# A change to a kernel

A Trainium2 kernel in raw Bass. Each change is traced through the code before it is run; then its result is given, and at the end why.

## The reference

~~~python
import numpy as np
import jax
import jax.numpy as jnp
def _softmax(x, axis=-1):
    return jax.nn.softmax(x, axis=axis)
def _gelu(x):
    return jax.nn.gelu(x, approximate=True)
def _silu(x):
    return jax.nn.silu(x)
def _sigmoid(x):
    return jax.nn.sigmoid(x)
def _layernorm(x, axis=-1, eps=1e-05):
    m = jnp.mean(x, axis=axis, keepdims=True)
    v = jnp.var(x, axis=axis, keepdims=True)
    return (x - m) / jnp.sqrt(v + eps)
def _scatter_add(tgt, idx, src, axis=0):
    return tgt.at[idx].add(src)
def _segment_sum(src, seg, n):
    return jax.ops.segment_sum(src, seg, n)
kernel_name = 'mk_seq_preln_d1_jaxref_r4_c6da50'
def setup_inputs(seed: int=0):
    np.random.seed(seed)
    _w = jnp.asarray
    def _L0_attn_setup():
        import jax, jax.numpy as jnp
        import numpy as np
        B, T, D = (4, 1024, 256)
        HD = 64
        H = D // HD
        C = 64
        key = jax.random.key(seed)
        k1, k2, k3 = jax.random.split(key, 3)
        out = jax.random.normal(k1, (B, T, D), jnp.float32)
        W_write = jax.random.normal(k2, (D, D), jnp.float32) * 0.03
        W_read = jax.random.normal(k3, (D, D), jnp.float32) * 0.03
        decay = jnp.full((H,), 4.6, jnp.float32)
        log_alpha = jnp.log(jnp.full((H,), 0.03, jnp.float32))
        return {'out': out, 'W_write': W_write, 'W_read': W_read, 'decay': decay, 'log_alpha': log_alpha}
    _L0_attn_in = _L0_attn_setup()
    def _L0_ffn_setup():
        import jax, jax.numpy as jnp
        import numpy as np
        NUM_EXPERTS = 8
        TOP_K = 2
        key = jax.random.key(seed)
        ks = jax.random.split(key, 6)
        B, S, D, F = (2, 512, 256, 1024)
        E = NUM_EXPERTS
        sd = 1.0 / np.sqrt(D)
        sf = 1.0 / np.sqrt(F)
        return {'x': jax.random.normal(ks[0], (B, S, D), dtype=jnp.float32), 'gate_w': jax.random.normal(ks[1], (E, D), dtype=jnp.float32) * sd, 'w1': jax.random.uniform(ks[2], (F, E, D), dtype=jnp.float32, minval=-sd, maxval=sd), 'b1': jax.random.uniform(ks[3], (E, F), dtype=jnp.float32, minval=-sd, maxval=sd), 'w2': jax.random.uniform(ks[4], (D, E, F), dtype=jnp.float32, minval=-sf, maxval=sf), 'b2': jax.random.uniform(ks[5], (E, D), dtype=jnp.float32, minval=-sf, maxval=sf)}
    _L0_ffn_in = _L0_ffn_setup()
    _d = {'L0_attn_out': _L0_attn_in['out'], 'L0_attn_W_write': _L0_attn_in['W_write'], 'L0_attn_W_read': _L0_attn_in['W_read'], 'L0_attn_decay': _L0_attn_in['decay'], 'L0_attn_log_alpha': _L0_attn_in['log_alpha'], 'L0_ffn_gate_w': _L0_ffn_in['gate_w'], 'L0_ffn_w1': _L0_ffn_in['w1'], 'L0_ffn_b1': _L0_ffn_in['b1'], 'L0_ffn_w2': _L0_ffn_in['w2'], 'L0_ffn_b2': _L0_ffn_in['b2']}
    _x0 = _d['L0_attn_out']
    _d['L0_attn_out'] = jax.random.normal(jax.random.fold_in(jax.random.key(seed), 1), (2, 2048, 256), dtype=_x0.dtype)
    del _x0
    return _d
def reference(L0_attn_out, L0_attn_W_write, L0_attn_W_read, L0_attn_decay, L0_attn_log_alpha, L0_ffn_gate_w, L0_ffn_w1, L0_ffn_b1, L0_ffn_w2, L0_ffn_b2):
    def _L0_attn_ref(out, W_write, W_read, decay, log_alpha):
        import jax, jax.numpy as jnp
        import numpy as np
        B, T, D = (4, 1024, 256)
        HD = 64
        H = D // HD
        C = 64
        Bb, Tt, Dd = out.shape
        d, Hh, Cc = (HD, D // HD, C)
        out32 = out.astype(jnp.float32)
        gamma = jax.nn.sigmoid(decay)
        log_gamma = jnp.log(gamma)
        v = (out32 @ W_write.T).reshape(Bb, Tt, Hh, d).transpose(0, 2, 1, 3)
        rk = out32.reshape(Bb, Tt, Hh, d).transpose(0, 2, 1, 3)
        wk = jnp.pad(rk[:, :, :-1], ((0, 0), (0, 0), (1, 0), (0, 0)))
        BH = Bb * Hh
        gamma_bh = jnp.tile(gamma, Bb)
        log_gamma_bh = jnp.tile(log_gamma, Bb)
        nC = Tt // Cc
        v_ch = v.reshape(BH, nC, Cc, d).transpose(1, 0, 2, 3)
        rk_ch = rk.reshape(BH, nC, Cc, d).transpose(1, 0, 2, 3)
        wk_ch = wk.reshape(BH, nC, Cc, d).transpose(1, 0, 2, 3)
        p = jnp.arange(Cc)
        diffs = jnp.clip(p[:, None] - 1 - p[None, :], 0)
        causal = p[:, None] > p[None, :]
        M = jnp.exp(diffs[None].astype(jnp.float32) * log_gamma_bh[:, None, None]) * causal[None]
        g_p = gamma_bh[:, None] ** p[None, :].astype(jnp.float32)
        g_w = gamma_bh[:, None] ** (Cc - 1 - p)[None, :].astype(jnp.float32)
        g_C = gamma_bh ** Cc
        def scan_fn(W, chunk):
            rk_c, wk_c, v_c = chunk
            inter = jnp.einsum('bij,bcj->bci', W, rk_c) * g_p[:, :, None]
            S = jnp.einsum('bcd,bkd->bck', rk_c, wk_c)
            intra = jnp.einsum('bck,bkd->bcd', S * M, v_c)
            W_new = g_C[:, None, None] * W + jnp.einsum('bci,bcj->bij', v_c * g_w[:, :, None], wk_c)
            return (W_new, inter + intra)
        W0 = jnp.zeros((BH, d, d), jnp.float32)
        _, reads = jax.lax.scan(scan_fn, W0, (rk_ch, wk_ch, v_ch))
        reads = reads.transpose(1, 0, 2, 3).reshape(Bb, Hh, Tt, d)
        alpha = jnp.exp(log_alpha)[None, :, None, None]
        reads = (alpha * reads).transpose(0, 2, 1, 3).reshape(Bb, Tt, Dd)
        return out + (reads @ W_read.T).astype(out.dtype)
    def _L0_ffn_ref(x, gate_w, w1, b1, w2, b2):
        import jax, jax.numpy as jnp
        import numpy as np
        NUM_EXPERTS = 8
        TOP_K = 2
        logits = jnp.einsum('bsd,ed->bse', x, gate_w)
        probs = jax.nn.softmax(logits, axis=-1)
        topk_probs, topk_idx = jax.lax.top_k(probs, TOP_K)
        oh = jax.nn.one_hot(topk_idx, NUM_EXPERTS, dtype=x.dtype)
        h = jnp.einsum('bsd,fed,bske->bskf', x, w1, oh)
        h = h + jnp.take(b1, topk_idx, axis=0)
        h = jax.nn.gelu(h)
        y = jnp.einsum('bskf,def,bske->bskd', h, w2, oh)
        y = y + jnp.take(b2, topk_idx, axis=0)
        out = jnp.sum(y * topk_probs[..., None], axis=-2)
        return out
    x = L0_attn_out
    x = x + _L0_attn_ref(_layernorm(x, axis=-1), L0_attn_W_write, L0_attn_W_read, L0_attn_decay, L0_attn_log_alpha)
    x = x + _L0_ffn_ref(_layernorm(x, axis=-1), L0_ffn_gate_w, L0_ffn_w1, L0_ffn_b1, L0_ffn_w2, L0_ffn_b2)
    return x
_drawn_inputs = setup_inputs
def setup_inputs(seed=0):
    import zlib
    import numpy as np
    out = dict(_drawn_inputs(seed))
    spreads = {'L0_attn_decay': (4.599999904632568, 0.2), 'L0_attn_log_alpha': (-3.5065579414367676, 0.2)}
    factors = {'L0_ffn_b1': 8.0, 'L0_ffn_b2': 8.0}
    for name, (base, spread) in spreads.items():
        noise = np.random.default_rng([zlib.crc32(name.encode()), seed]).standard_normal(out[name].shape)
        drawn = base * np.exp(spread * noise) if base else spread * noise
        out[name] = jnp.asarray(drawn.astype(out[name].dtype))
    for name, factor in factors.items():
        out[name] = (out[name] * factor).astype(out[name].dtype)
    return out
~~~

## The kernel

This version passes the check below. Parts that the changes do not touch are left out, as marked.

~~~python
from contextlib import ExitStack
import numpy as np
import concourse.bass as bass
from concourse import mybir
F32 = mybir.dt.float32
F16 = mybir.dt.float16
BF16 = mybir.dt.bfloat16
I32 = mybir.dt.int32
U32 = mybir.dt.uint32
ALU = mybir.AluOpType
ACT = mybir.ActivationFunctionType
AX = mybir.AxisListType
P = 128
B, T, D = 2, 2048, 256
H, HD = 4, 64
E, F = 8, 1024
KD = D // P
MF = F // P
NCH = T // P
TOK = B * T
EPS = 1e-5
TILE = 256
SQ = 32
NQ = P // SQ
CAP = TILE + TOK
HALF = TILE // 2
NW = -(-(2 * TOK - E * (TILE - 1)) // TILE)
NN = (2 * TOK - NW * TILE + E * (HALF - 1)) // HALF
NT = NW + NN
ROW = D + E + 1
WSCALE = 64.0
PIECE = 1024
NPIECE = E * 4
EW = 4 * 2 * PIECE
HIGH_LOW = ((0, 0), (0, 1), (1, 0))
LAG = 5
ROWS = 4
NE = 4
NF = NW - NE
WIDE = [i < NE or i % 2 == 0 for i in range(NT)]
assert NF == NN and sum(WIDE) == NW
GROUP = [sum(4 if w else 2 for w in WIDE[:i]) for i in range(NT + 1)]
UNIT = [sum(2 if w else 1 for w in WIDE[:i]) for i in range(NT + 1)]
NG = GROUP[NT]
GROUP_TILE = [i for i in range(NT) for _ in range(GROUP[i], GROUP[i + 1])]
STARTS = {GROUP[i]: i for i in range(2, NT)}
UNIT_TILE = [i for i in range(NT) for _ in range(UNIT[i], UNIT[i + 1])]
CONST = {}
# ... lines 49 to 54 left out
NCONST = _at
# ... lines 56 to 78 left out
def build(nc, x, w_write, w_read, decay, log_alpha, gate_w, experts, b1, b2, const, out):
    with ExitStack() as ctx:
        def sb(name, shape, dt=F32):
            return ctx.enter_context(nc.sbuf_tensor(name, shape, dt))
        def sem(name):
            return ctx.enter_context(nc.semaphore(name))
        sent = nc.dram_tensor("sent_rows", (E * CAP, ROW), F32, kind="Internal").ap()
# ... lines 86 to 89 left out
        def const_of(name, rows=P):
            a, w = CONST[name]
            return consts[0:rows, a:a + w]
        ident = const_of("ident")
        before = const_of("before")
        ident16 = sb("ident16", [P, P], F16)
        before16 = sb("before16", [P, P], BF16)
        ones16 = sb("ones16", [P, P], BF16)
        proj16 = sb("proj16", [P, 2, 2, KD * D], F16)
        wwT16 = proj16[:, :, 0].rearrange("p h (k d) -> p h k d", k=KD)
        wrT16 = proj16[:, :, 1].rearrange("p h (k d) -> p h k d", k=KD)
        gateT = sb("gateT", [P, KD, E])
        gam = sb("gam", [P, H])
        lng = sb("lng", [P, H + KD])
        alphas = sb("alphas", [P, H + KD])
        decayM = sb("decayM", [P, 2, KD, P])
        decayQ = sb("decayQ", [P, KD, P])
        decayK = sb("decayK", [P, H])
        decayC = sb("decayC", [P, KD])
        b1T = sb("b1T", [P, E, MF])
        minus_half = sb("minus_half", [P, 1])
        warm = sb("warm", [P, 1])
        zcol = sb("zcol", [P, B * KD, 1])
        base = sb("base", [P, E])
        token_i = sb("token_i", [P, 2 * NCH], I32)
        pad = sb("pad", [P, 2, ROW])
        tab = sb("tab", [P, 4 * E + 9 * NF])
        cmp, cmp2, cmp3 = (sb(n, [P, E * TOK // HALF]) for n in ("cmp", "cmp2", "cmp3"))
        tab_i = sb("tab_i", [P, 2 * NT], I32)
        tile_row_i = tab_i[:, 0:NT]
        tile_exp_i = tab_i[:, NT:2 * NT]
        tile_in = sb("tile_in", [P, 8, E + 1])
        b1_cur = sb("b1_cur", [P, 2, MF])
        gate_cur = sb("gate_cur", [P, 8])
        tileT = sb("tileT", [P, KD * TILE])
        ARENA = 13144
        arena = sb("arena", [P, ARENA])
        at = [0]
# ... lines 128 to 138 left out
        scores = carve(2 * H * P).rearrange("p (b s k t) -> p b s k t", b=2, s=2, k=KD)
        state = carve(B * KD * HD).rearrange("p (b k i) -> p b k i", b=2, k=KD)
        end_early = at[0]
        res = carve(4 * 2 * D)
# ... lines 143 to 149 left out
        at[0] = 0
# ... lines 151 to 187 left out
        psum = ctx.enter_context(nc.psum_tensor("psum", [P, 8, 512], F32))
# ... lines 189 to 196 left out
        ps_state = psum[:, 6, 0:B * KD * HD].rearrange("p (b k i) -> p b k i", b=2, k=KD)
# ... lines 198 to 204 left out
        setup_act = sem("setup_act")
        setup_dve = sem("setup_dve")
# ... lines 207 to 212 left out
        S = {n: sem(n) for n in (
# ... lines 214 to 232 left out
        def active(n, lag):
            return 0 <= n - lag < NCH
        def reached(eng, name, n):
            if n >= 0:
                eng.wait_ge(S[name], n + 1)
# ... lines 238 to 243 left out
        def stage_one(step):
            for n in range(NCH + 2):
                step(n)
# ... lines 247 to 250 left out
        def res_of(n):
            a = (n % 4) * (B * D)
            return res[:, a:a + B * D].rearrange("p (b d) -> p b d", b=B)
        def both(rows, n):
            return rows[0:B * T, :].rearrange("(b t) d -> t b d", b=B)[n * P:(n + 1) * P]
        def splits(n):
            return [2 * n, 2 * n + 1] if n < NCH else []
        def has(i):
            return 0 <= i < NT
# ... lines 260 to 274 left out
        def _(sp):
# ... lines 276 to 294 left out
            def step(n):
                par = n % 2
                if active(n + 1, 0) and n > 0:
                    load_x(n + 1, 1 - par)
                for j in splits(n + 1):
                    load_piece(j)
                if n in (4, 5):
                    sp.wait_ge(setup_dve, 18)
                    for e in range((n - 4) * E // 2, (n - 3) * E // 2):
                        sp.dma_start(sent[e * CAP:e * CAP + TILE, :].rearrange("(p c) w -> p (c w)", c=2),
                                     pad[:].rearrange("p c w -> p (c w)")).then_inc(pad_out, 16)
                    if n == 5:
                        sp.wait_ge(setup_pool, 3)
                        sp.dma_start(out[TOK:TOK + TILE, :].rearrange("(p c) d -> p (c d)", c=2),
                                     zrow).then_inc(zrow_out, 16)
                if n == NCH + 1:
                    sp.wait_ge(early_done, 1)
                    for m in range(NCH - LAG - ROWS, NCH - LAG):
                        scattered(sp, m)
                    for name in ("res_done", "xn_done", "keys_done", "xT_ps"):
                        reached(sp, name, NCH - 1)
                    load_rows(0)
                    load_rows(1)
                if active(n, 3):
                    m = n - 3
                    reached(sp, "x1_done", m)
                    if active(n, 1):
                        reached(sp, "res_done", m + 2)
                    sp.dma_start(both(out, m), res_of(m)).then_inc(x1_out[1 - par], 16)
# ... lines 324 to 355 left out
        def _(pool):
# ... lines 357 to 365 left out
            def step(n):
                par = n % 2
                if active(n, 5):
                    m = n - 5
                    if m == 0:
                        pool.wait_ge(setup_dve, 18)
                    scattered(pool, m - ROWS)
                    pool.tensor_copy(row[:, m % ROWS, :, ROW - 1].bitcast(I32),
                                     token_i[:, 2 * m:2 * m + 2]).then_inc(S["token_done"], 1)
                for lag, moments, ve, rs, shift, got, mid, end, last, used, ago in (
                        (0, moments1, ve1, rs1[par], shift1[par], "moments1_done", "ve1_done", "rs1_done",
                         "shift1_done", "res_done", 1),
                        (3, moments2, ve2, rs2, shift2, "moments2_done", "ve2_done", "rs2_done", "shift2_done",
                         "xm_done", 0)):
                    if active(n, lag):
                        m = n - lag
                        reached(pool, got, m)
                        reached(pool, used, m - ago - 1)
                        pool.tensor_scalar(ve, moments[:, :, 1], EPS, None, ALU.add)
                        pool.tensor_scalar(shift, moments[:, :, 0], -1.0, None, ALU.mult).then_inc(S[mid], 1)
                        reached(pool, mid, m)
                        pool.tensor_tensor(rs, ve, minus_half[:].to_broadcast([P, B]), ALU.pow).then_inc(S[end], 1)
                        reached(pool, end, m)
                        pool.tensor_tensor(shift, shift, rs, ALU.mult).then_inc(S[last], 1)
                if active(n, 0):
                    pool.tensor_scalar(gain1[par], rs1[par], 1.0, None, ALU.add).then_inc(S["gain1_done"], 1)
                if active(n, 5):
                    m = n - 5
                    for name in ("token_done", "xm_done", "gates_done", "slot_i_done"):
                        reached(pool, name, m)
                    for b in range(B):
                        for k in range(2):
                            at_bk = slot_i[:, m % ROWS, 2 * b + k:2 * b + k + 1]
                            pool.indirect_dma_start(
                                out=sent, out_offset=bass.IndirectOffsetOnAxis(ap=at_bk, axis=0),
                                in_=row[:, m % ROWS, b, :], in_offset=None).then_inc(row_out[m % ROWS], 16)
# ... lines 402 to 423 left out
        def _(a):
            a.wait_ge(decay_in, 32)
            a.activation(gam[:], gam[:], ACT.Exp, scale=-1.0).then_inc(setup_act, 1)
            a.wait_ge(setup_dve, 2)
            a.activation(lng[:, 0:H], gam[:], ACT.Ln).then_inc(setup_act, 1)
            a.wait_ge(setup_act, 2)
            a.wait_ge(const_in, 16)
            for h in range(H):
                a.activation(decayM[:, h % 2, h // 2, :], const_of("gap"), ACT.Exp, scale=lng[:, h:h + 1],
                             bias=alphas[:, h:h + 1])
            a.activation(decayK[:], lng[:, 0:H], ACT.Exp, scale=const_of("left")).then_inc(setup_act, 1)
            a.wait_ge(setup_dve, 6)
            for k in range(KD):
                a.activation(decayQ[:, k, :], const_of("index"), ACT.Exp, scale=lng[:, H + k:H + k + 1],
                             bias=alphas[:, H + k:H + k + 1]).then_inc(setup_act, 1)
            a.activation(decayC[:], lng[:, H:H + KD], ACT.Exp, scale=float(P)).then_inc(setup_act, 1)
            a.wait_ge(setup_act, 6)
            def split_high(j):
                a.wait_ge(w_in[j % 4], 16 * (j // 4 + 1))
                reached(a, "wlo_done", j - 1)
                a.activation(halves[:, j * 2 * PIECE:j * 2 * PIECE + PIECE], weights[:, (j + 1) * PIECE:(j + 2) * PIECE],
                             ACT.Copy, scale=WSCALE).then_inc(S["whi_done"], 1)
            def normed_transposed(m):
                reached(a, "mT_ps", m)
                reached(a, "logit_ps", m - 1)
                a.activation(xmT.rearrange("p b k t -> p (b k t)"), ps_mT.rearrange("p b k t -> p (b k t)"),
                             ACT.Copy).then_inc(S["mT_done"], 1)
            def high_tile(i):
                came(a, "turned_done", i)
                came(a, "h_ps", GROUP[max(i - 1, 0)] - 1)
                n = rows_of(i)
                a.activation(turned[:, i % 2, 0, :, 0:n].rearrange("p k (g t) -> p k g t", t=SQ),
                             tileT[:, 0:KD * n].rearrange("p (g k t) -> p k g t", k=KD, t=SQ),
                             ACT.Copy).then_inc(S2["thi_done"], 1)
            def exponential(m):
                reached(a, "shifted_done", m)
                a.activation(shifted, shifted, ACT.Exp).then_inc(S["exp_done"], 1)
            def normalise(m):
                reached(a, "shift2_done", m)
                if m < 2:
                    a.wait_ge(setup_dve, 14)
                scattered(a, m - ROWS)
                for b in range(B):
                    last = a.activation(row[:, m % ROWS, b, 0:D], res_of(m)[:, b], ACT.Identity, scale=rs2[:, b:b + 1],
                                        bias=shift2[:, b:b + 1])
                last.then_inc(S["xm_done"], 1)
            def chunk_keys(m):
                s = m % 2
                reached(a, "xn_done", m)
                reached(a, "state_ps", m - 2)
                for h in range(H):
                    d = slice(h * HD, (h + 1) * HD)
                    last = a.activation(keys[:, s, :, d], xn[:, s, :, d], ACT.Copy,
                                        scale=decayK[:, h:h + 1])
                last.then_inc(S["keys_done"], 1)
            def chunk_values(m):
                reached(a, "val_ps", m)
                reached(a, "state_ps", m - 1)
                reached(a, "read_ps", m - 1)
                a.activation(vals, ps_val, ACT.Copy, scale=1.0 / WSCALE).then_inc(S["val_done"], 1)
            def chunk_normalise(m):
                s = m % 2
                reached(a, "shift1_done", m)
                reached(a, "xT_ps", m - 2)
                for b in range(B):
                    last = a.activation(xn[:, s, b], xt[:, s, b], ACT.Identity, scale=rs1[s][:, b:b + 1],
                                        bias=shift1[s][:, b:b + 1])
                last.then_inc(S["xn_done"], 1)
            def reads_high(m):
                s = m % 2
                reached(a, "read_ps", m)
                reached(a, "proj_ps", m - 1)
                reached(a, "readlo_done", m - 1)
                a.activation(readsT[:, 0, s, :, :, 1:P + 1].rearrange("p b k t -> p (b k) t"),
                             ps_read.rearrange("p b k t -> p (b k) t"), ACT.Copy)
                a.activation(readsT[:, 0, 1 - s, :, :, 0:1].rearrange("p b k t -> p (b k) t"),
                             ps_read[:, :, :, P - 1:P].rearrange("p b k t -> p (b k) t"),
                             ACT.Copy).then_inc(S["read_done"], 1)
            def chunk_high(m):
                s = m % 2
                reached(a, "xT_ps", m)
                reached(a, "score_ps", m - 2)
                reached(a, "val_ps", m - 2)
                a.activation(xnT[:, 0, s, :, :, 0:P].rearrange("p b k t -> p (b k) t"),
                             ps_xT.rearrange("p b k t -> p (b k) t"), ACT.Copy).then_inc(S["xT_done"], 1)
            def last_column(m):
                if m < NCH:
                    reached(a, "xT_ps", m)
                reached(a, "read_ps", m - 3)
                s = (m - 1) % 2
                for k in range(KD):
                    src = zcol[:, 0:B] if m == NCH else ps_xT[:, :, k, 0:1]
                    a.activation(queries[:, s, :, k, P - 1:P], src, ACT.Copy, scale=decayQ[:, k, P - 1:P])
                src = zcol[:] if m == NCH else ps_xT[:, :, :, 0:1].rearrange("p b k t -> p (b k) t")
                a.activation(xnT[:, 0, s, :, :, P:P + 1].rearrange("p b k t -> p (b k) t"), src,
                             ACT.Copy).then_inc(S["xcol_done"], 1)
            def chunk_residual(m):
                s = m % 2
                reached(a, "gain1_done", m)
                loaded(a, x1_out[s], m - 4, s)
                for b in range(B):
                    last = a.activation(res_of(m)[:, b], xt[:, s, b], ACT.Identity, scale=gain1[s][:, b:b + 1],
                                        bias=shift1[s][:, b:b + 1])
                last.then_inc(S["res_done"], 1)
            def step(n):
                if n == 1:
                    a.wait_ge(proj_in, 32)
                    a.activation(proj16[:, 0].rearrange("p w c -> p (w c)"), proj_words.rearrange("p w c -> p (w c)"),
                                 ACT.Copy, scale=WSCALE).then_inc(setup_act, 1)
                if 1 < n <= NCH + 1:
                    last_column(n - 1)
                if active(n, 1):
                    chunk_high(n - 1)
                for j in splits(n)[0:1]:
                    split_high(j)
                if active(n, 1):
                    chunk_residual(n - 1)
                if active(n, 5):
                    exponential(n - 5)
                if active(n, 4):
                    normed_transposed(n - 4)
                if active(n, 2):
                    chunk_values(n - 2)
                for j in splits(n)[1:2]:
                    split_high(j)
                if active(n, 1):
                    chunk_keys(n - 1)
                if active(n, 0):
                    chunk_normalise(n)
                if n == NCH + 1:
                    high_tile(0)
                if active(n, 2):
                    reads_high(n - 2)
                if active(n, 3):
                    normalise(n - 3)
            stage_one(step)
            def gelu(g):
                i = GROUP_TILE[g]
                came(a, "h_ps", g)
                if g == GROUP[i]:
                    came(a, "prep_done", i)
                if g == 0:
                    for name in ("read_ps", "state_ps"):
                        reached(a, name, NCH - 1)
                came(a, "split_done", g - 2)
# ... lines 569 to 575 left out
            def scale(i):
                for u in units(i):
                    came(a, "ybias_done", u)
                    a.activation(yout[:, u % 4], yout[:, u % 4], ACT.Copy,
                                 scale=gate_cur[:, u % 8:u % 8 + 1]).then_inc(S2["yout_done"], 1)
            normed_transposed(NCH - 2)
            exponential(NCH - 3)
            exponential(NCH - 2)
# ... lines 584 to 586 left out
            high_tile(1)
            normed_transposed(NCH - 1)
            gelu(2)
            exponential(NCH - 1)
# ... lines 591 to 599 left out
        def _(v):
            v.wait_ge(setup_act, 1)
            v.tensor_scalar(gam[:], gam[:], 1.0, None, ALU.add).then_inc(setup_dve, 1)
            v.wait_ge(setup_dve, 1)
            v.reciprocal(gam[:], gam[:]).then_inc(setup_dve, 1)
            for got, table in ((1, alphas), (2, lng)):
                v.wait_ge(setup_act, got)
                for side in range(2):
                    rows = slice(side * HD, (side + 1) * HD)
                    v.tensor_copy(table[rows, H:H + KD],
                                  table[rows, 0:H].rearrange("p (k s) -> p k s", s=2)[:, :, side]).then_inc(setup_dve, 1)
            v.memset(ones16[:], 1.0).then_inc(setup_dve, 1)
            v.wait_ge(const_in, 16)
            v.tensor_copy(base[:], const_of("region")).then_inc(setup_dve, 1)
            v.tensor_copy(token_i[:], const_of("token")).then_inc(setup_dve, 1)
            v.tensor_copy(ident16[:], ident).then_inc(setup_dve, 1)
            v.tensor_copy(before16[:], before).then_inc(setup_dve, 1)
            v.wait_ge(setup_pool, 4)
            for c in range(2):
                a0 = CONST["padtoken"][0] + c
                v.tensor_copy(pad[:, c, ROW - 1:ROW].bitcast(I32), consts[:, a0:a0 + 1]).then_inc(setup_dve, 1)
            v.wait_ge(setup_dve, 13)
            def split_low(j):
                reached(v, "whi_done", j)
                v.scalar_tensor_tensor(out=halves[:, j * 2 * PIECE + PIECE:(j + 1) * 2 * PIECE],
                                       in0=weights[:, (j + 1) * PIECE:(j + 2) * PIECE], scalar=WSCALE,
                                       in1=halves[:, j * 2 * PIECE:j * 2 * PIECE + PIECE], op0=ALU.mult,
                                       op1=ALU.subtract).then_inc(S["wlo_done"], 1)
            def moments(n):
                reached(v, "stats1_done", n)
                reached(v, "ve1_done", n - 1)
                for b in range(B):
                    last = v.bn_aggr(moments1[:, b], stats1[:, b])
                last.then_inc(S["moments1_done"], 1)
            def largest(m):
# ... lines 635 to 643 left out
                last.then_inc(S["top_at_done"], 1)
            def choose(m):
                reached(v, "top_at_done", m)
                v.tensor_tensor(pick[:], const_of("experts").unsqueeze(1).unsqueeze(1).to_broadcast([P, B, 2, E]),
                                top_at[:, :, 0:2].unsqueeze(3).to_broadcast([P, B, 2, E]),
                                ALU.is_equal).then_inc(S["pick_done"], 1)
                reached(v, "pick_done", m)
                reached(v, "rank_ps", m - 1)
                v.tensor_tensor(mask[:], pick[:, :, 0], pick[:, :, 1], ALU.add).then_inc(S["mask_done"], 1)
            def weigh_gates(m):
                reached(v, "exp_done", m)
                v.tensor_reduce(esum, shifted, AX.X, ALU.add).then_inc(S["esum_done"], 1)
                reached(v, "mask_done", m)
                v.tensor_tensor(masked, shifted, mask[:], ALU.mult).then_inc(S["masked_done"], 1)
            def place(m):
                reached(v, "rank_ps", m)
                reached(v, "base_done", m - 1)
                v.tensor_tensor(slots, ps_rank, base[:].unsqueeze(1).to_broadcast([P, B, E]),
                                ALU.add).then_inc(S["slots_done"], 1)
                reached(v, "esum_done", m)
                v.reciprocal(rsum, esum).then_inc(S["rsum_done"], 1)
                reached(v, "slots_done", m)
                v.tensor_tensor(base[:], ps_total, base[:], ALU.add).then_inc(S["base_done"], 1)
                v.tensor_tensor(picked[:], pick[:], slots.unsqueeze(2).to_broadcast([P, B, 2, E]),
                                ALU.mult).then_inc(S["picked_done"], 1)
                reached(v, "rsum_done", m)
                reached(v, "masked_done", m)
                scattered(v, m - ROWS)
                v.tensor_tensor(row[:, m % ROWS, :, D:D + E], masked, rsum.unsqueeze(2).to_broadcast([P, B, E]),
                                ALU.mult).then_inc(S["gates_done"], 1)
                reached(v, "picked_done", m)
                with nc.allow_low_precision(reason="whole numbers below 2**24"):
                    v.tensor_reduce(slot_i[:, m % ROWS], picked[:].rearrange("p b k e -> p (b k) e"), AX.X,
                                    ALU.add).then_inc(S["slot_i_done"], 1)
            def residual(m):
                reached(v, "proj_ps", m)
                reached(v, "res_done", m)
                v.scalar_tensor_tensor(out=res_of(m), in0=ps_proj, scalar=1.0 / WSCALE, in1=res_of(m),
                                       op0=ALU.mult, op1=ALU.add).then_inc(S["x1_done"], 1)
            def residual_stats(m):
                reached(v, "moments2_done", m - 1)
                reached(v, "x1_done", m)
                for b in range(B):
                    last = v.bn_stats(stats2[:, b], res_of(m)[:, b])
                last.then_inc(S["stats2_done"], 1)
            def residual_moments(m):
                reached(v, "stats2_done", m)
                reached(v, "ve2_done", m - 1)
                for b in range(B):
                    last = v.bn_aggr(moments2[:, b], stats2[:, b])
                last.then_inc(S["moments2_done"], 1)
            def logits(m):
                reached(v, "logit_ps", m)
                reached(v, "top_at_done", m - 1)
                v.tensor_copy(logit, ps_logit).then_inc(S["logit_done"], 1)
            def chunk_stats(m):
                s = m % 2
                reached(v, "moments1_done", m - 1)
                loaded(v, x_in[s], m, s)
                for b in range(B):
                    last = v.bn_stats(stats1[:, b], xt[:, s, b])
                last.then_inc(S["stats1_done"], 1)
            def carry(m):
                if m == 0:
                    v.wait_ge(setup_act, 6)
                reached(v, "state_ps", m)
                reached(v, "read_ps", m)
                reached(v, "state_done", m - 1)
                for k in range(KD):
                    last = v.scalar_tensor_tensor(out=state[:, :, k], in0=state[:, :, k], scalar=decayC[:, k:k + 1],
                                                  in1=ps_state[:, :, k], op0=ALU.mult, op1=ALU.add)
                last.then_inc(S["state_done"], 1)
            def chunk_low(m):
                s = m % 2
                reached(v, "xT_done", m)
                reached(v, "xcol_done", m - 1)
                last = v.tensor_tensor(xnT[:, 1, s, :, :, 0:P].rearrange("p b k t -> p (b k) t"),
                                       ps_xT.rearrange("p b k t -> p (b k) t"),
                                       xnT[:, 0, s, :, :, 0:P].rearrange("p b k t -> p (b k) t"),
                                       ALU.subtract)
                if m > 0:
                    last = v.tensor_tensor(xnT[:, 1, 1 - s, :, :, P:P + 1].rearrange("p b k t -> p (b k) t"),
                                           ps_xT[:, :, :, 0:1].rearrange("p b k t -> p (b k) t"),
                                           xnT[:, 0, 1 - s, :, :, P:P + 1].rearrange("p b k t -> p (b k) t"),
                                           ALU.subtract)
                last.then_inc(S["xlo_done"], 1)
            def weigh_scores(m):
                if m == 0:
                    v.wait_ge(setup_act, 7)
                    v.scalar_tensor_tensor(out=proj16[:, 1].rearrange("p w c -> p (w c)"),
                                           in0=proj_words.rearrange("p w c -> p (w c)"), scalar=WSCALE,
                                           in1=proj16[:, 0].rearrange("p w c -> p (w c)"), op0=ALU.mult,
                                           op1=ALU.subtract).then_inc(setup_dve, 1)
                    for side in range(2):
                        for k in range(KD):
                            v.tensor_tensor(decayM[:, side, k, :], decayM[:, side, k, :], before,
                                            ALU.mult).then_inc(setup_dve, 1)
                    v.wait_ge(setup_dve, 18)
                reached(v, "score_ps", m)
                reached(v, "read_ps", m - 1)
                for b in range(B):
                    last = v.tensor_tensor(scores[:, b].rearrange("p s k t -> p s (k t)"), ps_score[:, :, b],
                                           decayM[:].rearrange("p s k t -> p s (k t)"), ALU.mult)
                last.then_inc(S["score_done"], 1)
            def chunk_queries(m):
                s = m % 2
                if m == 0:
                    v.wait_ge(setup_act, 6)
                reached(v, "read_ps", m - 2)
                for b in range(B):
                    last = v.tensor_tensor(queries[:, s, b, :, 0:P - 1], ps_xT[:, b, :, 1:P],
                                           decayQ[:, :, 0:P - 1], ALU.mult)
                last.then_inc(S["queries_done"], 1)
            def reads_low(m):
                s = m % 2
                reached(v, "read_done", m)
                for to, frm, slot in ((slice(1, P + 1), slice(0, P), s), (slice(0, 1), slice(P - 1, P), 1 - s)):
                    last = v.tensor_tensor(readsT[:, 1, slot, :, :, to].rearrange("p b k t -> p (b k) t"),
                                           ps_read[:, :, :, frm].rearrange("p b k t -> p (b k) t"),
                                           readsT[:, 0, slot, :, :, to].rearrange("p b k t -> p (b k) t"),
                                           ALU.subtract)
                last.then_inc(S["readlo_done"], 1)
            def step(n):
                if n == NCH:
                    early()
                if active(n, 0):
                    chunk_stats(n)
                if active(n, 5):
                    largest(n - 5)
                if active(n, 1):
                    chunk_low(n - 1)
                if n == NCH + 1:
                    reached(v, "xcol_done", NCH - 1)
                    v.tensor_copy(xnT[:, 1, (NCH - 1) % 2, :, :, P:P + 1].rearrange("p b k t -> p (b k) t"),
                                  zcol[:]).then_inc(S["xlo_done"], 1)
                if active(n, 3):
                    carry(n - 3)
                if active(n, 0):
                    moments(n)
                for j in splits(n)[0:1]:
                    split_low(j)
                if active(n, 3):
                    residual(n - 3)
                if active(n, 2):
                    weigh_scores(n - 2)
                if active(n, 3):
                    residual_stats(n - 3)
                if active(n, 5):
                    choose(n - 5)
                if active(n, 3):
                    residual_moments(n - 3)
                if n == NCH + 1:
                    turn(0)
                for j in splits(n)[1:2]:
                    split_low(j)
                if active(n, 5):
                    weigh_gates(n - 5)
                if active(n, 1):
                    chunk_queries(n - 1)
                if active(n, 5):
                    place(n - 5)
                if n == NCH + 1:
                    low_tile(0)
                if active(n, 2):
                    reads_low(n - 2)
                if active(n, 4):
                    logits(n - 4)
            count = [0]
            def link(ins):
                count[0] += 1
                ins.then_inc(table_step, 1)
                v.wait_ge(table_step, count[0])
            tiles, ends, firsts, spare = (tab[:, i * E:(i + 1) * E] for i in range(4))
            t_shift, t_exp, t_begin, t_off, t_end, t_first, t_own, t_base, t_start = (
                tab[:, 4 * E + i * NF:4 * E + (i + 1) * NF] for i in range(9))
            def count_tiles(rows, steps, n):
                c3 = cmp[:, 0:E * n].rearrange("p (e j) -> p e j", e=E)
                link(v.tensor_tensor(c3, rows.unsqueeze(2).to_broadcast([P, E, n]),
                                     const_of(steps).unsqueeze(1).to_broadcast([P, E, n]), ALU.is_gt))
                link(v.tensor_reduce(tiles, c3, AX.X, ALU.add))
                c4 = cmp[:, 0:E * E].rearrange("p (e j) -> p e j", e=E)
                link(v.tensor_tensor(c4, tiles.unsqueeze(1).to_broadcast([P, E, E]),
                                     const_of("upto").rearrange("p (e j) -> p e j", e=E), ALU.mult))
                link(v.tensor_reduce(ends, c4, AX.X, ALU.add))
            def early():
# ... lines 829 to 839 left out
                c6 = cmp2[:, 0:NE * E].rearrange("p (t e) -> p t e", t=NE)
                link(v.tensor_tensor(c6, c5, spread, ALU.mult))
                v.tensor_scalar(t_base[:, t], t_exp[:, t], float(CAP), float(TILE), ALU.mult, ALU.add)
                v.tensor_scalar(spare, spare, float(NE), None, ALU.min)
                link(v.tensor_reduce(t_begin[:, t], c6, AX.X, ALU.max))
# ... lines 845 to 847 left out
                link(v.scalar_tensor_tensor(out=t_start[:, t], in0=t_off[:, t], scalar=float(TILE), in1=t_base[:, t],
                                            op0=ALU.mult, op1=ALU.add))
                v.scalar_tensor_tensor(out=firsts, in0=firsts, scalar=float(TILE), in1=const_of("region"),
                                       op0=ALU.mult, op1=ALU.add)
# ... lines 852 to 927 left out
            def turn(i):
                v.wait_ge(rows_ld[i % 2], 16 * NQ * (i // 2 + 1))
                came(v, "tlo_done", i - 1)
                w = slice(0, KD * rows_of(i))
                v.transpose(tileT[:, w], tile_rows[:, i % 2, w]).then_inc(S2["turned_done"], 1)
            def low_tile(i):
                came(v, "thi_done", i)
                n = rows_of(i)
                view = lambda part: turned[:, i % 2, part, :, 0:n].rearrange("p k (g t) -> p k g t", t=SQ)
                v.tensor_tensor(view(1), tileT[:, 0:KD * n].rearrange("p (g k t) -> p k g t", k=KD, t=SQ), view(0),
                                ALU.subtract).then_inc(S2["tlo_done"], 1)
# ... lines 939 to 1007 left out
        def _(pe):
# ... lines 1009 to 1029 left out
            def score_experts(m):
                reached(pe, "mT_done", m)
                if m == 0:
                    pe.wait_ge(gate_in, 32)
                for b in range(B):
                    for k in range(KD):
                        last = pe.matmul(ps_logit[:, b], xmT[:, b, k], gateT[:, k], start=(k == 0),
                                         stop=(k == KD - 1))
                last.then_inc(S["logit_ps"], 1)
            def rank(m):
                reached(pe, "mask_done", m)
                if m == 0:
                    pe.wait_ge(setup_dve, 18)
                reached(pe, "x1_done", min(m + 2, NCH - 1))
                if m > NCH - LAG:
                    reached(pe, "base_done", m - 1)
                pe.matmul(ps_rank, before16[:], mask[:], start=True, stop=True)
                pe.matmul(ps_rank[:, 1], ones16[:], mask[:, 0], start=False, stop=True, skip_group_check=True)
                pe.matmul(ps_total, ones16[:], mask[:, 0], start=True, stop=False)
                pe.matmul(ps_total, ones16[:], mask[:, 1], start=False, stop=True).then_inc(S["rank_ps"], 1)
            def turn_chunk(m):
                s = m % 2
# ... lines 1052 to 1057 left out
            def weigh(m):
                s = m % 2
                reached(pe, "xlo_done", m + 1)
                reached(pe, "score_done", m - 1)
                for b in range(B):
                    for side in range(2):
                        d = slice(side * HD, (side + 1) * HD)
                        for k in range(KD):
                            for at, (x, y) in enumerate(HIGH_LOW):
                                last = pe.matmul(ps_score[:, side, b, k * P:(k + 1) * P],
                                                 xnT[d, x, s, b, k, 0:P], xnT[d, y, s, b, k, 1:P + 1],
                                                 start=(at == 0), stop=(at == 2))
                last.then_inc(S["score_ps"], 1)
            def values(m):
                s = m % 2
                reached(pe, "xlo_done", m + 1)
                reached(pe, "val_done", m - 1)
                if m == 0:
                    pe.wait_ge(setup_dve, 14)
                for b in range(B):
                    for at, (k, x, w) in enumerate(three):
                        last = pe.matmul(ps_val[:, b], xnT[:, x, s, b, k, 1:P + 1], wwT16[:, w, k],
                                         start=(at == 0), stop=(at == len(three) - 1))
                last.then_inc(S["val_ps"], 1)
            def reads(m):
                s = m % 2
                reached(pe, "val_done", m)
                reached(pe, "state_done", m - 1)
                reached(pe, "queries_done", m)
                if m == 0:
                    pe.wait_ge(setup_pool, 2)
                reached(pe, "score_done", m)
                reached(pe, "readlo_done", m - 1)
                for b in range(B):
                    for k in range(KD):
                        for side in range(2):
                            h = 2 * k + side
                            pe.matmul(ps_read[side * HD:(side + 1) * HD, b, k], vals[:, b, h * HD:(h + 1) * HD],
                                      scores[:, b, side, k], start=(b == 0 and k == 0), stop=True,
                                      skip_group_check=True)
                for b in range(B):
                    for k in range(KD):
                        for side in range(2):
                            d = slice(side * HD, (side + 1) * HD)
                            last = pe.matmul(ps_read[d, b, k], state[d, b, k], queries[d, s, b, k],
                                             start=False, stop=True, skip_group_check=True)
                last.then_inc(S["read_ps"], 1)
            def states(m):
                s = m % 2
                reached(pe, "keys_done", m)
                for b in range(B):
                    for h in range(H):
                        d, cols = slice(h % 2 * HD, (h % 2 + 1) * HD), slice(h * HD, (h + 1) * HD)
                        last = pe.matmul(ps_state[d, b, h // 2], keys[:, s, b, cols], vals[:, b, cols],
                                         start=True, stop=True)
                last.then_inc(S["state_ps"], 1)
            def step(n):
                if active(n, 1):
                    turn_chunk(n - 1)
                if active(n, 3):
                    project(n - 3)
                if active(n, 4):
                    turn_normed(n - 4)
                if active(n, 2):
                    weigh(n - 2)
                if active(n, 2):
                    values(n - 2)
                if active(n, 4):
                    score_experts(n - 4)
                if active(n, 2):
                    reads(n - 2)
                if active(n, 5):
                    rank(n - 5)
                if active(n, 2):
                    states(n - 2)
            stage_one(step)
            def w1_of(e, k, lo, m):
                return halves[:, bass.ds(e * EW + ((2 * k + lo) * PIECE + m * P), P)]
            def w2_of(e, m):
                both_halves = halves[:, bass.ds(e * EW + (2 * (2 + m // 4) * PIECE + m % 4 * D), 2 * PIECE)]
                return both_halves.rearrange("p (l c) -> p l c", l=2)[:, :, 0:D]
            e_of = {}
            def load_experts(i):
                k = min(NE, NT - i)
                _, got = nc.values_load_multi_w_load_instructions(
                    tile_exp_i[0:1, i:i + k], engines=(mybir.EngineType.PE,), min_val=0, max_val=E - 1,
                    skip_runtime_bounds_check_because="the table holds a minimum with the last expert")
                for n, e in enumerate(got):
                    e_of[i + n] = e
            def pair(f, z):
# ... lines 1148 to 1162 left out
                for r in range(4):
                    if f is not None:
                        for mm, k in [(r // 2, r % 2)] if WIDE[i] else [(r, 0), (r, 1)]:
                            for at, (lo, part) in enumerate(((0, 0), (0, 1), (1, 0))):
                                last = pe.matmul(ps_h[:, f % 2, mm * n:(mm + 1) * n],
                                                 w1_of(e_of[i], k, lo, per * (f - GROUP[i]) + mm),
                                                 turned[:, i % 2, part, k, 0:n],
                                                 start=(k == 0 and at == 0), stop=(k == KD - 1 and at == 2))
                        if r == 3:
                            last.then_inc(S2["h_ps"], 1)
# ... lines 1173 to 1207 left out
def kernel(L0_attn_out, L0_attn_W_write, L0_attn_W_read, L0_attn_decay, L0_attn_log_alpha,
# ... lines 1209 to 1229 left out
    args = [nc.dram_tensor(f"in_{n}", v.shape, mybir.dt.from_np(v.dtype), kind="ExternalInput").ap()
            for n, v in arrays.items()]
    out = nc.dram_tensor("out", (TOK + TILE, D), F32, kind="ExternalOutput").ap()
# ... lines 1233 to 1236 left out
~~~

## The check

Each version is built for the chip and then run in the instruction-level simulator with its race detector on. The run must end, and the outputs must be finite and agree with the reference within bounds. A version can fail by a data race, a semaphore race, a deadlock, NaN or inf, wrong values, a read of memory that it has not written, or a refusal by the build. The simulator fills memory that was never written with NaN and refuses most reads of bytes that still belong to an earlier tile.

## Change 1, to the kernel above

~~~diff
--- before.py
+++ after.py
@@ -106,6 +106,7 @@
         decayQ = sb("decayQ", [P, KD, P])
         decayK = sb("decayK", [P, H])
         decayC = sb("decayC", [P, KD])
+        fade = sb("fade", [P, KD, P])
         b1T = sb("b1T", [P, E, MF])
         minus_half = sb("minus_half", [P, 1])
         warm = sb("warm", [P, 1])
@@ -467,6 +468,9 @@
                     last = a.activation(row[:, m % ROWS, b, 0:D], res_of(m)[:, b], ACT.Identity, scale=rs2[:, b:b + 1],
                                         bias=shift2[:, b:b + 1])
                 last.then_inc(S["xm_done"], 1)
+            def carry(m):
+                reached(a, "state_ps", m)
+                a.activation(state, ps_state, ACT.Copy).then_inc(S["state_done"], 1)
             def chunk_keys(m):
                 s = m % 2
                 reached(a, "xn_done", m)
@@ -530,26 +534,28 @@
                     a.wait_ge(proj_in, 32)
                     a.activation(proj16[:, 0].rearrange("p w c -> p (w c)"), proj_words.rearrange("p w c -> p (w c)"),
                                  ACT.Copy, scale=WSCALE).then_inc(setup_act, 1)
+                if active(n, 3):
+                    carry(n - 3)
                 if 1 < n <= NCH + 1:
                     last_column(n - 1)
                 if active(n, 1):
                     chunk_high(n - 1)
+                if active(n, 1):
+                    chunk_residual(n - 1)
                 for j in splits(n)[0:1]:
                     split_high(j)
+                if active(n, 4):
+                    normed_transposed(n - 4)
                 if active(n, 1):
-                    chunk_residual(n - 1)
+                    chunk_keys(n - 1)
+                if active(n, 2):
+                    chunk_values(n - 2)
                 if active(n, 5):
                     exponential(n - 5)
-                if active(n, 4):
-                    normed_transposed(n - 4)
-                if active(n, 2):
-                    chunk_values(n - 2)
+                if active(n, 0):
+                    chunk_normalise(n)
                 for j in splits(n)[1:2]:
                     split_high(j)
-                if active(n, 1):
-                    chunk_keys(n - 1)
-                if active(n, 0):
-                    chunk_normalise(n)
                 if n == NCH + 1:
                     high_tile(0)
                 if active(n, 2):
@@ -703,16 +709,6 @@
                 for b in range(B):
                     last = v.bn_stats(stats1[:, b], xt[:, s, b])
                 last.then_inc(S["stats1_done"], 1)
-            def carry(m):
-                if m == 0:
-                    v.wait_ge(setup_act, 6)
-                reached(v, "state_ps", m)
-                reached(v, "read_ps", m)
-                reached(v, "state_done", m - 1)
-                for k in range(KD):
-                    last = v.scalar_tensor_tensor(out=state[:, :, k], in0=state[:, :, k], scalar=decayC[:, k:k + 1],
-                                                  in1=ps_state[:, :, k], op0=ALU.mult, op1=ALU.add)
-                last.then_inc(S["state_done"], 1)
             def chunk_low(m):
                 s = m % 2
                 reached(v, "xT_done", m)
@@ -738,7 +734,9 @@
                         for k in range(KD):
                             v.tensor_tensor(decayM[:, side, k, :], decayM[:, side, k, :], before,
                                             ALU.mult).then_inc(setup_dve, 1)
-                    v.wait_ge(setup_dve, 18)
+                    for k in range(KD):
+                        v.tensor_scalar(fade[:, k], ident, decayC[:, k:k + 1], None, ALU.mult).then_inc(setup_dve, 1)
+                    v.wait_ge(setup_dve, 20)
                 reached(v, "score_ps", m)
                 reached(v, "read_ps", m - 1)
                 for b in range(B):
@@ -777,37 +775,35 @@
                     v.tensor_copy(xnT[:, 1, (NCH - 1) % 2, :, :, P:P + 1].rearrange("p b k t -> p (b k) t"),
                                   zcol[:]).then_inc(S["xlo_done"], 1)
                 if active(n, 3):
-                    carry(n - 3)
+                    residual(n - 3)
                 if active(n, 0):
                     moments(n)
+                if active(n, 5):
+                    choose(n - 5)
+                if active(n, 3):
+                    residual_stats(n - 3)
+                if active(n, 2):
+                    weigh_scores(n - 2)
                 for j in splits(n)[0:1]:
                     split_low(j)
-                if active(n, 3):
-                    residual(n - 3)
-                if active(n, 2):
-                    weigh_scores(n - 2)
-                if active(n, 3):
-                    residual_stats(n - 3)
-                if active(n, 5):
-                    choose(n - 5)
                 if active(n, 3):
                     residual_moments(n - 3)
                 if n == NCH + 1:
                     turn(0)
-                for j in splits(n)[1:2]:
-                    split_low(j)
                 if active(n, 5):
                     weigh_gates(n - 5)
                 if active(n, 1):
                     chunk_queries(n - 1)
+                if active(n, 4):
+                    logits(n - 4)
                 if active(n, 5):
                     place(n - 5)
+                for j in splits(n)[1:2]:
+                    split_low(j)
                 if n == NCH + 1:
                     low_tile(0)
                 if active(n, 2):
                     reads_low(n - 2)
-                if active(n, 4):
-                    logits(n - 4)
             count = [0]
             def link(ins):
                 count[0] += 1
@@ -1105,11 +1101,18 @@
             def states(m):
                 s = m % 2
                 reached(pe, "keys_done", m)
+                if m == 1:
+                    pe.wait_ge(setup_dve, 20)
                 for b in range(B):
                     for h in range(H):
                         d, cols = slice(h % 2 * HD, (h % 2 + 1) * HD), slice(h * HD, (h + 1) * HD)
                         last = pe.matmul(ps_state[d, b, h // 2], keys[:, s, b, cols], vals[:, b, cols],
-                                         start=True, stop=True)
+                                         start=True, stop=(m == 0), skip_group_check=True)
+                if m > 0:
+                    for b in range(B):
+                        for k in range(KD):
+                            last = pe.matmul(ps_state[:, b, k], fade[:, k], state[:, b, k], start=False, stop=True,
+                                             skip_group_check=True)
                 last.then_inc(S["state_ps"], 1)
             def step(n):
                 if active(n, 1):
@@ -1122,12 +1125,12 @@
                     weigh(n - 2)
                 if active(n, 2):
                     values(n - 2)
+                if active(n, 5):
+                    rank(n - 5)
                 if active(n, 4):
                     score_experts(n - 4)
                 if active(n, 2):
                     reads(n - 2)
-                if active(n, 5):
-                    rank(n - 5)
                 if active(n, 2):
                     states(n - 2)
             stage_one(step)
~~~

### Trace

1. The diff, in order.
 - Adds `fade = sb("fade", [P, KD, P])`: 256 fp32, 1 KiB per partition.
 - Adds an ACT `carry(m)`: a copy of `ps_state` (bank 6) to `state`, incrementing `state_done`.
 - ACT `step`: `carry` goes first, then residual, split, normed, keys, values, exponential, normalise, split.
 - Removes the DVE `carry`, with its waits on `setup_act` 6, `state_ps`, `read_ps` and `state_done`.
 - `weigh_scores(0)` fills `fade`, two more `setup_dve` increments; its wait becomes 20.
 - DVE `step`: reordered; `logits` comes before `place`, and the splits come later.
 - PE `states`: a wait on `setup_dve` 20 at m = 1, `stop=(m == 0)`, and for m > 0 four matmuls of `fade[:, k]` by `state[:, b, k]` with `start=False`.
 - PE `step`: `rank` comes before `score_experts` and `reads`.

2. `setup_dve` counts: gam add 1, reciprocal 2, four table copies 6, `ones16` 7, base 8, token 9, `ident16` 10, `before16` 11, pads 13, `proj16` 14, `decayM` 18, `fade` 20. The new 20 is right. Other waits on 14 and 18 still name the same instructions, since the vector queue is strict FIFO.

3. Is `decayC` written before `fade` reads it? `setup_act` runs gam 1, lng 2, decayK 3, decayQ 4 and 5, decayC 6, proj16 7. `fade` comes after `v.wait_ge(setup_act, 7)`. `ident` arrived under `v.wait_ge(const_in, 16)`. PE reads `fade` first at m = 1, after its wait on 20. At PE step 3, DVE step 2 holds `weigh_scores(0)`, which needs only `score_ps` 0, so that wait ends.

4. Shapes of the added matmul: the stationary operand `fade[:, k]` is [128, 128] fp32, the moving operand `state[:, b, k]` is [128, 64] fp32, the output is [128, 64] in bank 6. `fade[:, k]` is diag(decayC[:, k]). Rows 0-63 carry head 2k and rows 64-127 head 2k+1, as the table copies lay out. The product is decayC[p] * state[p], as intended. ScalarE may read PSUM and write SBUF, so the new copy is legal.

5. Order around `state`. ACT `carry(m)` waits on `state_ps` m. That increment sits on the last PE matmul of `states(m)`, and matmuls complete in program order, so `reads(m)` and the `fade` matmuls have read `state` by then. `states(m+1)` comes after `reads(m+1)`, which waits on `state_done` m, so bank 6 is not overwritten and `state` is not read too early. For m = 0, `reads(0)` waits on `setup_pool` 2 before `states(0)`, so the initial write is ordered before `carry(0)` through PE. The removed `read_ps` wait is thus covered by `state_ps`.

6. Does the accumulation add up? `ps_state` is `psum[:, 6, 0:B * KD * HD]`, 256 columns of one 2 KiB bank. Block (b, k) takes columns (2b + k) * 64 onward. By the Trainium skill's PSUM page, a first matmul of a group clears the written-bits of the whole bank on each quadrant it touches, and a matmul without that flag adds only where the bit is set and overwrites elsewhere. `states(1)` by hand, quadrants 0-1 (even h, d = 0:64):
 - b=0 h=0, `start=True`: clears the bank's bits, sets columns 0-63.
 - b=0 h=2, `start=True`: clears again, sets 64-127; the bits of 0-63 are gone.
 - b=1 h=0: clears, sets 128-191.
 - b=1 h=2: clears, sets 192-255.
 Odd h does the same in quadrants 2-3. Only columns 192-255 end with bits set; the data of the other three blocks is intact with clear bits.

7. The `fade` matmuls of `states(1)` follow with `start=False`. (0,0) writes columns 0-63, where the bits are clear: it overwrites the fresh key-value sum with decayC * state0. (0,1) and (1,0) do likewise. (1,1) finds its bits set and adds. After `carry(1)`, three blocks hold only decayC * W0, with chunk 1 missing; one block is right. The passing version's `start=True` on each block was harmless because nothing accumulated afterwards. `reads` shows the form that respects the bits: `start=(b == 0 and k == 0)`.

8. Middle trip, m = 8: the same matmuls run, so blocks (0,0), (0,1) and (1,0) hold decayC^8 * state0. Last, m = 15: its result is not carried at all, since `carry` runs to step NCH + 1 = 17 and reaches m = 14. All heads of batch 0 and heads 0-1 of batch 1 lose every chunk but chunk 0 from the inter-chunk term. Everything stays finite.

9. How large is that? gamma is near 0.99, so gamma^128 is about 0.28, and tokens of the previous chunk weigh heavily on early rows of a chunk. A value has spread about 0.03 * 16 = 0.48, a key-query product about 8, the sum over some 50 effective tokens about 27. Times alpha 0.03 and the read projection (0.48), the missing term is a few tenths per element on outputs of order one, and it also shifts the expert choice. No rounding allowance plausibly covers it.

10. Could a deadlock come first? In PE step n, `rank(n-5)` needs `mask_done` n-5 and `x1_done` n-3. On DVE, `residual(n-3)` needs `proj_ps` n-3, earlier in PE step n, and `choose` follows it before `weigh_scores`. `logits(n-4)` needs `logit_ps` n-4, whose `mT_done` comes from ACT after the first split; its `wlo_done` partner is the last split of DVE step n-1. That sits after `place(n-6)`, which needs `rank_ps` n-6 from PE step n-1. ACT `chunk_values(n-2)` needs `val_ps`, before `rank`. `reads(n-2)` needs `queries_done`, issued before `logits`. No cycle in the printed lines.

11. Does moving `logits` or `rank` open a race? `ps_logit` is rewritten by `score_experts(n-4)` after `weigh(n-2)` has waited on `xlo_done` n-1, issued by DVE step n after step n-1's `logits`. `ps_rank` is rewritten after `x1_done` n-3, from DVE step n, after `place(n-6)`; in the tail `base_done` m-1 covers it. `logit` itself is overwritten only after `largest(n-5)` on the same queue, with its `top_at_done` wait.

12. Bank positions of `ps_rank`, `ps_logit`, `ps_mT` and the rest are left out, so a collision of the ACT `carry` with a neighbour in bank 6 cannot be tested. The `state` area now has a later last reader, `states(NCH-1)`. `gelu(0)` waits on `state_ps` NCH-1, but `load_rows` and the later arena layout are left out. The printed lines show no fault there.

13. Weighing: steps 6 to 8 give a fault that is certain on every schedule, from m = 1 on. It raises no error, since `skip_group_check=True` is set on both sides. Synchronisation closes in steps 2 to 5, 10 and 11; hidden bank sharing stays a small possibility. The forecast is finite outputs that disagree with the reference.

Verdict before the run: it gives wrong values (chance of passing: 4 in 100).

### Result

The version gave wrong values.

~~~text
output 0 (2, 2048, 256): relative error 1.414e-01 (under 2e-2 is asked for); farthest at (0, 264, 154): -4.406595230102539 for -1.5915457010269165
~~~

## Trying a fix

Steps 6 and 7 found it: row 264 of batch 0 lies in chunk 2, which needs the chunk 1 sum that `fade` overwrote, hence -4.41 for -1.59 and 1.414e-01. Only each side's first `states` matmul may clear bank 6, so `start` must be limited to that.

~~~diff
--- before.py
+++ after.py
@@ -1108,5 +1108,5 @@
                         d, cols = slice(h % 2 * HD, (h % 2 + 1) * HD), slice(h * HD, (h + 1) * HD)
                         last = pe.matmul(ps_state[d, b, h // 2], keys[:, s, b, cols], vals[:, b, cols],
-                                         start=True, stop=(m == 0), skip_group_check=True)
+                                         start=(b == 0 and h < 2), stop=(m == 0), skip_group_check=True)
                 if m > 0:
                     for b in range(B):
~~~

For h = 0 and h = 1 of batch 0 the start clears the bank on that side's quadrants; the other blocks find clear bits and overwrite, and all four `fade` matmuls then find set bits and add. No other group comes between these matmuls on the tensor queue. Counts, waits and space are unchanged. What remains is a fault in left-out lines, such as a neighbour in bank 6 or a late race, that the wrong values hid; that seems unlikely. Chance of passing: 91 in 100.

The patched version passed the check.

The pass confirms that the accumulation now agrees with the reference and that no race or deadlock stood behind the wrong values; the patched version was not run on a chip. The patch cures the fault and gives up no part of the change. Too strong is "Only each side's first `states` matmul may clear bank 6, so `start` must be limited to that". With `start=True` kept on every key matmul, issuing each block's `fade` matmul right after its two key matmuls would also keep its sum.

## Why change 1 failed

The deciding rule is on the Trainium skill's PSUM page: a first matmul clears the written-bits of the whole 2 KiB bank on the quadrants it touches, and a later matmul without the flag overwrites wherever the bit is clear. Before the change the vector engine applied the decay and nothing was accumulated onto these blocks, so cleared bits cost nothing. By that page a chip would give wrong numbers too, with no error (not run).

The trace in hindsight. The forecast was right. Steps 6 and 7 decided it, by following the written-bits of bank 6 through the eight key matmuls and the four `fade` matmuls. Step 3's "needs only `score_ps` 0" leaves out waits: `weigh_scores(0)` also waits on `setup_act` 7, which ACT gives in its step 1, and on `setup_dve` 20, which the vector engine's own instructions before it give, so the wait of `states(1)` still ends. Step 13's reason for the silence is "since `skip_group_check=True` is set on both sides"; the patched version keeps that argument. Step 9 was an estimate, and the relative error of the run settles its doubt. Step 12 rested on left-out bank positions and arena lines. The patched version keeps the new `carry`, the waits and the reordering of steps 5, 10, 11 and 12, and it passed, so those doubts close for the simulator only.

To carry over. When a matmul with `start=False` is added onto PSUM blocks that share a bank, list which columns of each quadrant have their written-bits set when it runs: where no transpose of 1- or 2-byte elements came between, those that matmuls have written since the last `start=True` there, that matmul's own columns included. Start flags that were harmless while each block had a single matmul can erase the accumulation.
